# Graph convolution followed by three conditioned transformer layers over pairs

A Trainium2 kernel in raw Bass, and a series of changes to it. Each change is traced through the code, then its result is given.

A graph layer prepares the residual `xres`, and three transformer layers then walk eight pairs each, 24 steps in all. Each engine queue runs its own instruction stream; in `body(t, kind, front, back)` the attention of step t overlaps the front of step t + 1 (first norm, queries, keys, values, row maxima) and the back of step t - 1 (projection and MLP). PSUM holds three `lin` banks, four score banks `scb` and one `avb`, and exponentials pass through the eight `prob` slots. `USES` lists the uses of the `lin` banks in order; `Kind` turns a name into a bank and a count, the tensor queue waits on `free` before it takes a bank, and readers wait on `full`. `exped`, `av_full`, `av_free`, `mx_full` and `mx_free` order the scores, the ring and the maxima.

## The inputs

The reference program's inputs, by name, type and shape:

~~~text
x: float32 [16, 256, 256]
cond_1024: float32 [16, 256]
mask_BxSxSx11_ik0: int32 [16, 256, 256, 11]
mask_BxS_bf0: bool [16, 256]
L0_cond_W_self: float32 [256, 512]
L0_cond_b_self: float32 [256]
L0_cond_w_bias: float32 [11]
L0_cond_b_bias: float32 []
L0_cond_Wq: float32 [2, 256, 256]
L0_cond_bq: float32 [2, 256]
L0_cond_Wk: float32 [2, 256, 256]
L0_cond_bk: float32 [2, 256]
L0_cond_Wout: float32 [2, 16, 16, 256]
L0_cond_bout: float32 [2, 256]
L1_cond_g1_w: float32 [256, 256]
L1_cond_g1_b: float32 [256]
L1_cond_b1_w: float32 [256, 256]
L1_cond_b1_b: float32 [256]
L1_cond_a1_w: float32 [256, 256]
L1_cond_a1_b: float32 [256]
L1_cond_g2_w: float32 [256, 256]
L1_cond_g2_b: float32 [256]
L1_cond_b2_w: float32 [256, 256]
L1_cond_b2_b: float32 [256]
L1_cond_a2_w: float32 [256, 256]
L1_cond_a2_b: float32 [256]
L1_cond_ln1_g: float32 [256]
L1_cond_ln1_b: float32 [256]
L1_cond_ln2_g: float32 [256]
L1_cond_ln2_b: float32 [256]
L1_cond_qkv_w: float32 [256, 768]
L1_cond_qkv_b: float32 [768]
L1_cond_proj_w: float32 [256, 256]
L1_cond_proj_b: float32 [256]
L1_cond_fc1_w: float32 [256, 1024]
L1_cond_fc1_b: float32 [1024]
L1_cond_fc2_w: float32 [1024, 256]
L1_cond_fc2_b: float32 [256]
L2_cond_w_qkv: float32 [256, 768]
L2_cond_w_proj: float32 [256, 256]
L2_cond_b_proj: float32 [256]
L2_cond_w_fc1: float32 [256, 1024]
L2_cond_b_fc1: float32 [1024]
L2_cond_w_fc2: float32 [1024, 256]
L2_cond_b_fc2: float32 [256]
L2_cond_w_ada: float32 [256, 1536]
L2_cond_b_ada: float32 [1536]
L3_cond_w_adaln1: float32 [512, 256]
L3_cond_b_adaln1: float32 [512]
L3_cond_w_adaln2: float32 [512, 256]
L3_cond_b_adaln2: float32 [512]
L3_cond_wq: float32 [256, 256]
L3_cond_bq: float32 [256]
L3_cond_wk: float32 [256, 256]
L3_cond_bk: float32 [256]
L3_cond_wv: float32 [256, 256]
L3_cond_bv: float32 [256]
L3_cond_wo: float32 [256, 256]
L3_cond_bo: float32 [256]
L3_cond_w1: float32 [1024, 256]
L3_cond_b1: float32 [1024]
L3_cond_w2: float32 [256, 1024]
L3_cond_b2: float32 [256]
~~~

## The kernel

This version passes the check below. Parts that the changes do not touch are left out, as marked.

~~~python
from contextlib import ExitStack
import numpy as np
import concourse.bass as bass
from concourse import mybir
F32 = mybir.dt.float32
F32R = mybir.dt.float32r
BF16 = mybir.dt.bfloat16
I32 = mybir.dt.int32
ALU = mybir.AluOpType
ACT = mybir.ActivationFunctionType
AX_X = mybir.AxisListType.X
P = 128
B, N, D = 16, 256, 256
C = D // P
H, DH = 16, 16
HC = P // DH
PAIRS = B // 2
T = 2 * N
TILES = T // P
BT = N // P
LAYERS = 3
DFF = 1024
J = DFF // P
NK, L = 20, 11
NEG = -9000000000000000.0
EPS = 1e-5
QSCALE = DH ** -0.5
PARTS = 3
Q_PART = (0, 0, 1, 1, 0, 2)
K_PART = (0, 1, 0, 1, 2, 0)
KR = 16 * len(Q_PART)
KA = KR + 1
KM = KA + PARTS
BIG = 1e30
GH = 4
G = H // GH
RING = 8
GR = GH * NK
SC = 4
UNITS = 2 * H
W_CHUNK = 512
# ... lines 42 to 49 left out
    def use(self, name, step):
        bank, k = self.where[name]
        return bank, step * self.uses[bank] + self.before.get(bank, 0) + k
    def after(self, steps):
        banks = set(self.uses) | set(self.before)
        return {b: self.before.get(b, 0) + steps * self.uses.get(b, 0) for b in banks}
class Chain:
    def __init__(self, eng, sem, step, per_step, at=0):
        self.eng, self.sem, self.base, self.per_step, self.k = eng, sem, step * per_step, per_step, at
    def link(self, ins):
# ... lines 60 to 67 left out
def settle(eng, passed, n):
    if not isinstance(n, int):
        eng.sem_inc(passed)
def graph_layer(nc, ins, xres, mod_p0, mod_p3, ident, identb, scr_mask):
    with ExitStack() as ctx:
        def sb(name, shape, dt=F32):
            return ctx.enter_context(nc.sbuf_tensor("g_" + name, shape, dt))
        def sem(name):
            return ctx.enter_context(nc.semaphore("g_" + name))
        bank = [ctx.enter_context(nc.psum_tensor(f"g_bank{i}", [P, 512], F32)) for i in range(8)]
        NW = 7
        NU = TILES * 2
# ... lines 80 to 158 left out
        def pair_loop(eng, step):
            step(0, True)
            with eng.Fori(1, PAIRS) as n:
                step(n, False)
        block = ctx.enter_context(nc.Block())
        @block.sync
        def _(sp):
            for dst, src in ((cond[:], "cond"), (wq_self[:], "wq_self"), (ident[:], "ident"), (gbias[:], "gbias"),
                             (lab[:], "lab"), (sel8[:], "sel8"), (sel80[:], "sel80"), (ada_b[:], "ada_b"),
                             (ln_gb[:], "ln_gb"), (out_b[:], "out_b")):
                sp.dma_start(dst, ins[src]).then_inc(consts, 16)
            sp.dma_start(xres[:, 0], ins["x"][0]).then_inc(x_in[0], 16)
            sp.dma_start(adj[:], ins["adj"][0]).then_inc(adj_in, 16)
            for i in range(NW):
                if i >= 2:
                    sp.wait_ge(w_split, 2 * (i - 1))
                sp.dma_start(w_raw[:, i % 2], ins["gw"][i]).then_inc(raw_in[i % 2], 16)
            sp.dma_start(mask[(LAYERS - 1) * B:], ins["mask"]).then_inc(mask_in, 16)
            sp.wait_ge(mask_done, 2)
            sp.dma_start(scr_mask, mask_rows[:]).then_inc(mask_out, 16)
            for i in range(1, PAIRS):
                sp.dma_start(xres[:, i], ins["x"][i]).then_inc(x_in[i], 16)
            for layer in range(LAYERS):
                if layer:
                    sp.wait_ge(mod_ps, layer)
                w = (6 if layer < 2 else 4) * D
                sp.dma_start(ada_w[:, :, 0:w], ins[f"ada{layer}"]).then_inc(ada_in, 16)
            with sp.Fori(1, PAIRS) as n:
                sp.wait_ge(adj_used, 2 * n)
                sp.dma_start(adj[:], ins["adj"][n]).then_inc(adj_in, 16)
            sp.wait_ge(mask_out, 16)
# ... lines 190 to 296 left out
        def _(dve):
# ... lines 298 to 315 left out
            for layer in range(LAYERS):
# ... lines 317 to 333 left out
                def vector_of(mod, k):
                    return mod[:, layer * PAIRS:(layer + 1) * PAIRS, :, :, k].rearrange("p n b c -> p c (n b)")
                for ln in range(2):
                    a_out, b_out = (vector_of(mod_p3, 2 + k) if ln else vector_of(mod_p0, k) for k in range(2))
                    gate, gb = vector_of(mod_p3, 4 * ln), vector_of(mod_p3, 4 * ln + 1)
                    shift_v, scale_v, gate_v = modv[:, 3 * ln], modv[:, 3 * ln + 1], modv[:, 3 * ln + 2]
                    if layer == 0:
# ... lines 341 to 345 left out
                        link(v.tensor_tensor(b_out, modt[:], shift_v, ALU.add))
                    else:
                        link(v.tensor_scalar(a_out, scale_v, 1.0, None, ALU.add))
                        link(v.tensor_copy(b_out, shift_v))
                    link(v.tensor_copy(gate, gate_v))
                    ob = out_b[:, layer, ln].unsqueeze(2).to_broadcast([P, C, B])
                    last = v.tensor_tensor(gb, gate_v, ob, ALU.mult)
                    link(last) if ln == 0 else last.then_inc(mod_done, 1)
            dve.wait_ge(mod_done, LAYERS)
            def step(n, first):
# ... lines 356 to 378 left out
                for i in range(2 * C):
                    src, done = wait_full(dve, f"q{i}", n)
                    if i >= 2 or not first:
                        dve.wait_ge(q_lo_done, 2 * C * n + i - 1)
                    v.tensor_scalar(q_f[:, i % 2], src[:], gbias[:, 1 + i // C, i % C:i % C + 1], QSCALE,
# ... lines 384 to 403 left out
                for d in range(2):
                    src, done = wait_full(dve, f"v{d}", n)
                    last = v.tensor_tensor(vbd[:, d].rearrange("p b g (h r) -> p (b g) h r", h=GH),
                                           src[0:GR].rearrange("p (q h r) -> p q h r", h=GH, r=DH),
                                           sel80[:].unsqueeze(1).unsqueeze(3).to_broadcast([GR, 2 * G, GH, DH]), ALU.mult)
                    last.then_inc(done, 1)
                soft = Chain(dve, soft_chain, n, 3 * NU).link
# ... lines 411 to 414 left out
                for u in range(NU):
                    src, done = wait_full(dve, f"aff{u}", n)
                    if u >= 2:
                        dve.wait_ge(exped, NU * n + u - 1)
                    elif not first:
                        dve.wait_ge(exped, NU * n)
                    a = aff[:, u % 2]
# ... lines 422 to 439 left out
        def _(act):
            a = nc.scalar
            act.wait_ge(consts, 160)
            a.activation(cond_silu[:], cond[:], ACT.Silu).then_inc(silu, 1)
            act.wait_ge(mod_raw, 1)
            a.activation(modv[:, 2], modv[:, 2], ACT.Tanh).then_inc(mod_tanh, 1)
            a.activation(modv[:, 5], modv[:, 5], ACT.Tanh).then_inc(mod_tanh, 1)
            def step(n, first):
                if first:
                    act.wait_ge(x_in[0], 16)
                else:
                    for i in (0, 1):
                        act.wait_ge(full[i], uses.use(f"xt{i}", n - 1)[1] + 1)
                    act.wait_ge(nz_ready, n)
                a.copy(x_tok[:], xres[:, n]).then_inc(x_copied, 1)
                for c in range(C):
                    src, done = wait_full(act, f"xt{c}", n)
                    if c == 0 and not first:
                        for i in (6, 7):
                            act.wait_ge(full[i], uses.use(f"back{i - 6}", n - 1)[1] + 1)
                    a.copy(feat[:, c], src[:]).then_inc(done, 1)
                for oc in range(C):
                    act.wait_ge(free[3 + oc], uses.use(f"s{oc}", n)[1] + 1)
                    a.activation(st[:, oc], st[:, oc], ACT.Identity, bias=gbias[:, 0, oc:oc + 1]).then_inc(s_ready, 1)
                for u in range(NU):
                    act.wait_ge(shifted, NU * n + u + 1)
                    a.activation(e[:, u], aff[:, u % 2], ACT.Exp).then_inc(exped, 1)
                for i in range(2 * G):
                    src, done = wait_full(act, f"wt{i}", n)
                    a.copy(wt[:, i // G, i % G], src[0:GR]).then_inc(done, 1)
                for c in range(C):
                    act.wait_ge(free[2 + c], uses.use(f"out{c}", n)[1] + 1)
                    a.activation(feat[:, c], feat[:, c], ACT.Relu, bias=bout[:, c:c + 1]).then_inc(relu_out, 1)
            act.wait_ge(ready, 3)
            step(0, True)
            for i in range(1, PAIRS):
                act.wait_ge(x_in[i], 16)
            with act.Fori(1, PAIRS) as n:
                step(n, False)
        @block.gpsimd
        def _(pool):
            g = nc.gpsimd
            def split(hi, lo, src, sem_, base):
                settle(pool, passed, base)
                g.tensor_scalar(hi, src, 1.0, None, ALU.mult).then_inc(sem_, 1)
                pool.wait_ge(sem_, base + 1)
                g.tensor_tensor(lo, src, hi.bitcast(F32), ALU.subtract).then_inc(sem_, 1)
            def step(n, first):
                for c in range(C):
                    pool.wait_ge(free[c], uses.use(f"xt{c}", n)[1] + 1)
                    if c == 0 and not first:
                        pool.wait_ge(full[4], uses.use("s1", n - 1)[1] + 1)
                    split(f_hi[:, c], f_lo[:, c], feat[:, c], xt_split, 2 * C * n + 2 * c)
                if not first:
                    pool.wait_ge(full[1], uses.use("k", n - 1)[1] + 1)
                for c in range(C):
                    pool.wait_ge(s_ready, C * n + c + 1)
                    split(s_hi[:, c], s_lo[:, c], st[:, c], s_split, 2 * C * n + 2 * c)
                if not first:
                    pool.wait_ge(full[3], uses.use("v1", n - 1)[1] + 1)
                for k, part in enumerate((s_hi, s_lo)):
                    pool.wait_ge(s_split, 2 * C * (n + 1))
                    settle(pool, passed, n)
                    for c in range(C):
                        for b in range(2):
                            last = g.tensor_copy(s_rep[:, k, c, b].rearrange("p (h m) -> p h m", h=GH),
                                                 part[:, c, b * N:b * N + NK].unsqueeze(1).to_broadcast([P, GH, NK]))
                    last.then_inc(rep_ready, 1)
                for i in range(2 * C):
                    pool.wait_ge(q_hi_done, 2 * C * n + i + 1)
                    g.tensor_tensor(q_lo[:, i], q_f[:, i % 2], q_hi[:, i].bitcast(F32), ALU.subtract).then_inc(q_lo_done, 1)
                for u in range(NU):
                    pool.wait_ge(dens, NU * n + u + 1)
                    g.tensor_tensor(e[:, u], e[:, u], den[:, u].unsqueeze(2).to_broadcast([P, H, NK]),
                                    ALU.mult).then_inc(weights, 1)
            pair_loop(pool, step)
USES = ([("proj0", 0, "B"), ("proj1", 1, "B"), ("ln1_0", 2, "F"), ("ln1_1", 0, "F"), ("mr1", 1, "M"), ("xa0", 2, "B"),
         ("xa1", 0, "B"), ("qk0", 1, "F"), ("qk1", 2, "F"), ("qk2", 0, "F"), ("qk3", 1, "F"), ("v0", 2, "F"),
         ("ln2_0", 0, "B"), ("ln2_1", 1, "B"), ("otm0", 2, "O"), ("otm1", 0, "O"), ("v1", 1, "F"), ("otm2", 2, "O"),
         ("otm3", 0, "O"), ("ofm0", 1, "O"), ("fc1_0", 2, "B"), ("ofm1", 0, "O")]
        + [(f"fc1_{j}", 2, "B") for j in range(1, J)] + [("fc2_0", 0, "B"), ("fc2_1", 1, "B")]
        + [("mr0", 2, "N"), ("xb0", 2, "B"), ("xb1", 0, "B")])
def uses_of(parts):
    return [(name, bank) for name, bank, part in USES if part in parts]
def transformer_layers(nc, ins, xres, mod_p0, mod_p3, ident, identb, out_dram, scr_qk, scr_max, scr_mask):
    STEPS = LAYERS * PAIRS
    with ExitStack() as ctx:
        def sb(name, shape, dt=F32):
            return ctx.enter_context(nc.sbuf_tensor("t_" + name, shape, dt))
        def sem(name):
            return ctx.enter_context(nc.semaphore("t_" + name))
        def ps(name):
            return ctx.enter_context(nc.psum_tensor("t_" + name, [P, 512], F32))
        lin = [ps(f"lin{i}") for i in range(3)]
        scb = [ps(f"scb{i}") for i in range(SC)]
        avb = ps("avb")
        w0_hi = sb("w0_hi", [P, C, 3 * D], F32R)
        w0_lo = sb("w0_lo", [P, C, 3 * D], F32R)
        wp_hi = sb("wp_hi", [P, C, D], F32R)
        wp_lo = sb("wp_lo", [P, C, D], F32R)
        w1_hi = sb("w1_hi", [P, C, DFF], F32R)
        w1_lo = sb("w1_lo", [P, C, DFF], F32R)
        w2_hi = sb("w2_hi", [P, J, D], F32R)
# ... lines 543 to 602 left out
        class Kind:
            def __init__(self, banks, at):
                self.banks, self.at = banks, at
            def full(self, eng, name):
                i, k = self.banks.use(name, self.at)
                eng.wait_ge(full[i], k + 1)
                return lin[i], free[i]
            def read(self, eng, name):
                i, k = self.banks.use(name, self.at)
                eng.wait_ge(free[i], k + 1)
            def take(self, pe, name):
                i, k = self.banks.use(name, self.at)
                if not isinstance(k, int) or k > 0:
                    pe.wait_ge(free[i], k)
                return lin[i], full[i]
        PACKS = len(Q_PART) + len(K_PART) + 1
        PRE = Kind(prelude, 0)
        FST = Kind(first_, 0)
        LST = Kind(last_, 0)
        TAIL = Kind(tail_, 0)
        W0_CHUNKS, W3_CHUNKS = len(w0_in), len(w3_in)
        CHUNKS = W0_CHUNKS + W3_CHUNKS
        LATE = 2
        MAXES = [4] * (J - 1) + [2]
        MR_AFTER = sum(MAXES[:J - 1])
        def schedule(eng, prelude_, body, back, switch0, switch3):
            prelude_()
            body(0, FST, True, False)
            with eng.Fori(1, PAIRS - 1) as t:
                body(t, Kind(middle_, t - 1), True, True)
            with eng.Fori(1, LAYERS) as l:
                switch0(l)
                with eng.Fori(0, 2) as i:
                    t = l * PAIRS + i - 1
                    body(t, Kind(middle_, t - 1), True, True)
                switch3(l)
                with eng.Fori(0, PAIRS - 2) as i:
                    t = l * PAIRS + i + 1
                    body(t, Kind(middle_, t - 1), True, True)
            body(STEPS - 1, LST, False, True)
            back(STEPS - 1, TAIL)
        block = ctx.enter_context(nc.Block())
        @block.tensor
        def _(pe):
            def mmx(out, w_hi, w_lo, oc, hi, lo):
                o = slice(oc * P, (oc + 1) * P)
# ... lines 649 to 663 left out
            def ln1(kind, n, c):
                pe.wait_ge(xh0_ready, TILES * (n + 1))
                to_features(kind, f"ln1_{c}", xh0, c)
# ... lines 667 to 679 left out
            def max_scores(n, b, h):
# ... lines 681 to 683 left out
                if v >= SC:
                    pe.wait_ge(mx_free, UNITS * n + v - SC + 1)
                elif not isinstance(n, int) or n > 0:
                    pe.wait_ge(exped, UNITS * n + v - SC + 1)
                for i in range(BT):
                    mm = pe.matmul(scb[v % SC][:, i * N:(i + 1) * N], qp[b][0:KA, h, i * P:(i + 1) * P], kp[b][0:KA, h, :],
                                   start=True, stop=True)
                mm.then_inc(mx_full, 1)
            def max_rows(kind, n, b):
                pe.wait_ge(max_chain, 8 * n + 4 * b + 4)
                out, done = kind.take(pe, f"mr{b}")
                settle(pe, passed, n)
                out = out[0:PARTS * H, 0:N // 2].bitcast(BF16)
                for i in range(BT):
                    mm = pe.transpose(out[:, i * P:(i + 1) * P], mm_parts[:, i].rearrange("p k h -> p (k h)"), identb[:])
                mm.then_inc(done, 1)
            def exp_scores(t, u):
                b, h = u // H, u % H
                if h == 0:
                    pe.wait_ge(mrow_in[b], 16 * (t + 1))
                if u >= SC:
                    pe.wait_ge(exped, UNITS * t + u - SC + 1)
                else:
                    pe.wait_ge(mx_free, UNITS * (t + 1) + u - SC + 1)
                for i in range(BT):
                    mm = pe.matmul(scb[u % SC][:, i * N:(i + 1) * N], kp[b][:, h, i * P:(i + 1) * P], qp[b][:, h, :],
                                   start=True, stop=True)
                mm.then_inc(sc_full, 1)
            def attend(t, gg):
                b, g = gg // G, gg % G
                pe.wait_ge(exped, UNITS * t + GH * (gg + 1))
                if gg or not isinstance(t, int) or t > 0:
                    pe.wait_ge(av_free, 2 * G * t + gg)
                for i in range(BT):
                    for hh in range(GH):
                        mm = pe.matmul(avb[32 * hh:32 * hh + 32, 0:N], vaug[:, b * BT + i, g * GH + hh, :],
                                       prob[:, (gg * GH + hh) % RING, i * N:(i + 1) * N], start=(i == 0), stop=(i == BT - 1),
                                       skip_group_check=True)
                mm.then_inc(av_full, 1)
# ... lines 723 to 728 left out
            def o_features(kind, n, b):
# ... lines 730 to 736 left out
                mm.then_inc(done, 1)
            def project(kind, n, oc):
                pe.wait_ge(o_split, C * (n + 1))
                out, done = kind.take(pe, f"proj{oc}")
                mmx(out[:], wp_hi, wp_lo, oc, h0_hi, h0_lo).then_inc(done, 1)
# ... lines 742 to 745 left out
            def ln2(kind, n):
                pe.wait_ge(xh3_ready, TILES * (n + 1))
                for c in range(C):
                    to_features(kind, f"ln2_{c}", xh3, c)
            def fc1(kind, n, j):
                pe.wait_ge(h3_split, C * (n + 1))
                out, done = kind.take(pe, f"fc1_{j}")
                mmx(out[:], w1_hi, w1_lo, j, h3_hi, h3_lo).then_inc(done, 1)
            def fc2(kind, n, j):
                pe.wait_ge(gelu_split, J * n + j + 1)
                for oc in range(C):
                    i, k = kind.banks.use(f"fc2_{oc}", kind.at)
                    if j == 0:
                        kind.take(pe, f"fc2_{oc}")
# ... lines 760 to 769 left out
            def switch0(l):
                pe.wait_ge(w_split, 2 * (CHUNKS * l + W0_CHUNKS))
                settle(pe, passed, l)
            def switch3(l):
                pe.wait_ge(w_split, 2 * CHUNKS * (l + 1))
                settle(pe, passed, l)
            def maxes(n):
                left = iter([(b, h) for b in range(2) for h in range(H)])
                def some(k):
                    for _ in range(k):
                        max_scores(n, *next(left))
                return some
            def prelude_():
                switch0(0)
                pe.wait_ge(ready, 5)
                for c in range(C):
                    ln1(PRE, 0, c)
                for i in range(2 * C):
                    qk(PRE, 0, i)
                for b in range(2):
                    values(PRE, 0, b)
                some = maxes(0)
                some(MR_AFTER)
                max_rows(PRE, 0, 0)
                some(UNITS - MR_AFTER)
                switch3(0)
            def mlp(kind, n, extra):
                for j in range(J):
                    if j + 1 < J:
                        fc1(kind, n, j + 1)
                    extra(j, 0)
                    fc2(kind, n, j)
                    extra(j, 1)
                for i in range(2):
                    x_out_back(kind, n, i)
                extra(J, 0)
            def body(t, kind, front, back):
                slots = {}
                def at(u, f, *args):
                    slots.setdefault(u, []).append(lambda: f(kind, *args))
                if back:
                    for oc in range(C):
                        at(1 + oc, project, t - 1, oc)
                if front:
                    for c in range(C):
                        at(2 + c, ln1, t + 1, c)
                at(4, max_rows, t, 1)
                if back:
                    for i in range(2):
                        at(6 + i, x_mid_back, t - 1, i)
                if front:
                    for i in range(2 * C):
                        at(9 + 2 * i, qk, t + 1, i)
                    at(19, values, t + 1, 0)
                if back:
                    at(23, ln2, t - 1)
                for i in range(BT):
                    at(29 + i, o_tokens, t, i)
                for u in range(UNITS):
                    exp_scores(t, u)
                    if u % GH == 2 and u > GH:
                        attend(t, u // GH - 1)
                    for f in slots.get(u, []):
                        f()
                attend(t, 2 * G - 1)
                if front:
                    values(kind, t + 1, 1)
                for i in range(BT, TILES):
                    o_tokens(kind, t, i)
                o_features(kind, t, 0)
                if back:
                    fc1(kind, t - 1, 0)
                o_features(kind, t, 1)
                some = maxes(t + 1)
                if back:
                    def extra(j, k):
                        if front:
                            some(MAXES[j] // 2 if j < J else LATE)
                            if j == J - 2 and k == 1:
                                max_rows(kind, t + 1, 0)
                    mlp(kind, t - 1, extra)
                elif front:
                    some(MR_AFTER)
                    max_rows(kind, t + 1, 0)
                    some(UNITS - MR_AFTER)
            def back(t, kind):
                for oc in range(C):
                    project(kind, t, oc)
                for i in range(2):
                    x_mid_back(kind, t, i)
                ln2(kind, t)
                fc1(kind, t, 0)
                mlp(kind, t, lambda j, k: None)
            schedule(pe, prelude_, body, back, switch0, switch3)
        @block.vector
        def _(dve):
            v = nc.vector
            def norm_stats(x, k, n, st):
                settle(dve, passed, n)
                for i in range(TILES):
# ... lines 870 to 881 left out
            def front_norm(n):
                norm_stats(xres[:, n % PAIRS], 0, n, st0)
                normalise(xres[:, n % PAIRS], 0, n, rstd0, xh0, xh0_ready)
            def load_m0(n):
                v.tensor_copy(m0[:], mod_p0[:, n]).then_inc(m0_ready, 1)
            def load_m3(n):
                v.tensor_copy(m3[:], mod_p3[:, n]).then_inc(m3_ready, 1)
            def round_h0(kind, n):
                if not isinstance(n, int) or n > 1:
                    kind.full(dve, "proj1")
                for c in range(C):
# ... lines 893 to 909 left out
            def qk(kind, n, i):
                src, done = kind.full(dve, f"qk{i}")
                link = Chain(dve, qk_chain, n, 3 * 2 * C, 3 * i).link
                if not isinstance(n, int) or n > 0 or i >= 2:
                    dve.wait_ge(scr_in[i % 2], 16 * (2 * n + i // 2))
                    dve.wait_ge(part3, 2 * C * n + i - 1)
                p = parts[:, i % 2]
                last = v.tensor_scalar(qf[:], src[:], bias0[:, i:i + 1], QSCALE if i < C else 1.0, ALU.add, ALU.mult)
                last.then_inc(done, 1)
                kind.read(dve, f"qk{i}")
# ... lines 920 to 922 left out
            def values(kind, n, b):
                src, done = kind.full(dve, f"v{b}")
                if not isinstance(n, int) or n > 0:
                    dve.wait_ge(av_full, 2 * G * n - (0 if b else G))
                v.tensor_copy(vaug[:, b * BT:(b + 1) * BT, :, 0:DH],
                              src[:].rearrange("p (i h d) -> p i h d", i=BT, h=H)).then_inc(done, 1)
                kind.read(dve, f"v{b}")
            def row_max(n, b, h):
                u = b * H + h
                dve.wait_ge(mx_full, UNITS * n + u + 1)
                v.tensor_reduce(mx[:, :, h], scb[u % SC][:].rearrange("p (i k) -> p i k", i=BT), AX_X,
                                ALU.max).then_inc(mx_free, 1)
            def max_parts(n, b):
                dve.wait_ge(mx_free, UNITS * n + H * (b + 1))
                link = Chain(dve, max_chain, n, 8, 4 * b).link
                link(v.tensor_scalar(mm_parts[:, :, 0], mx[:], -1.0, None, ALU.mult))
# ... lines 939 to 941 left out
            def max_rows(kind, n, b):
                src, done = kind.full(dve, f"mr{b}")
                if b or not isinstance(n, int) or n > 0:
                    dve.wait_ge(mt_scr, 16 * (2 * n + b))
                v.tensor_copy(mt[:], src[0:PARTS * H, 0:N // 2].bitcast(BF16)).then_inc(done, 1)
# ... lines 947 to 953 left out
            def add_x(kind, name, n, i):
# ... lines 955 to 957 left out
                kind.read(dve, name)
            def split_weights(l, base, loaded, chunks):
                for k, (hi, lo) in enumerate(chunks):
                    dve.wait_ge(loaded[k], 16 * (l + 1))
                    v.tensor_copy(hi, prob[:, k % RING]).then_inc(w_split, 1)
                    dve.wait_ge(w_split, 2 * (CHUNKS * l + base + k) + 1)
                    v.tensor_tensor(lo, prob[:, k % RING], hi.bitcast(F32), ALU.subtract).then_inc(w_split, 1)
            def pieces(hi, lo):
                h, o = (x[:].rearrange("p a b -> p (a b)") for x in (hi, lo))
                return [(h[:, k:k + W_CHUNK], o[:, k:k + W_CHUNK]) for k in range(0, h.shape[1], W_CHUNK)]
# ... lines 968 to 974 left out
            def maxima(kind, n, units):
                for u in units:
                    row_max(n, u // H, u % H)
                    if u % H == H - 1:
                        max_parts(n, u // H)
                    if u == MR_AFTER - 1:
                        max_rows(kind, n, 0)
            def prelude_():
                v.memset(vaug[:, :, :, DH:], 1.0).then_inc(ready, 1)
                for b in range(2):
                    v.memset(kp[b][KR:KM], 1.0).then_inc(ready, 1)
                    v.memset(qp[b][KR:KA], 1.0).then_inc(ready, 1)
                front_norm(0)
                load_m0(0)
                switch0(0)
                round_h0(PRE, 0)
                for i in range(2 * C):
                    qk(PRE, 0, i)
                for b in range(2):
                    values(PRE, 0, b)
                front_norm(1)
                dve.wait_ge(bias_v_in, 16)
                switch3(0)
                maxima(PRE, 0, range(UNITS))
            def body(t, kind, front, back):
                if front:
                    load_m0(t + 1)
                if back:
                    load_m3(t - 1)
                if front:
                    round_h0(kind, t + 1)
                max_rows(kind, t, 1)
                if back:
                    for i in range(2):
                        add_x(kind, f"xa{i}", t - 1, i)
                    norm_stats(xres[:, (t - 1) % PAIRS], 1, t - 1, st3)
                if front:
                    for i in range(C):
                        qk(kind, t + 1, i)
                if back:
                    normalise(xres[:, (t - 1) % PAIRS], 1, t - 1, rstd3, xh3, xh3_ready)
                if front:
                    for i in range(C, 2 * C):
                        qk(kind, t + 1, i)
                    values(kind, t + 1, 0)
                if back:
                    round_h3(kind, t - 1)
                if front:
                    front_norm(t + 2)
                for i in range(BT):
                    o_norm(kind, t, i)
                if front:
                    values(kind, t + 1, 1)
                for i in range(BT, TILES):
                    o_norm(kind, t, i)
                o_out(kind, t)
                late = UNITS - LATE if back else UNITS
                if front:
                    maxima(kind, t + 1, range(late))
                if back:
                    for i in range(2):
                        add_x(kind, f"xb{i}", t - 1, i)
                if front:
                    maxima(kind, t + 1, range(late, UNITS))
            def back(t, kind):
                load_m3(t)
                for i in range(2):
                    add_x(kind, f"xa{i}", t, i)
                norm_stats(xres[:, t % PAIRS], 1, t, st3)
                normalise(xres[:, t % PAIRS], 1, t, rstd3, xh3, xh3_ready)
                round_h3(kind, t)
                for i in range(2):
                    add_x(kind, f"xb{i}", t, i)
            schedule(dve, prelude_, body, back, switch0, switch3)
        @block.scalar
        def _(act):
# ... lines 1051 to 1059 left out
            def ln1(kind, n):
                act.wait_ge(m0_ready, n + 1)
                if not isinstance(n, int) or n > 0:
                    act.wait_ge(h0_split, C * n)
                if not isinstance(n, int) or n > 1:
                    act.wait_ge(o_split, C * (n - 1))
                modulate(kind, ("ln1_0", "ln1_1"), h0, m0, 0, 1)
            def project(kind, n):
                act.wait_ge(m3_ready, n + 1)
                modulate(kind, ("proj0", "proj1"), h3, m3, 0, 1)
            def ln2(kind, n):
                for i in range(2):
                    kind.full(act, f"xa{i}")
                modulate(kind, ("ln2_0", "ln2_1"), h3, m3, 2, 3)
            def gelus(kind, n):
                for j in range(J):
                    src, done = kind.full(act, f"fc1_{j}")
                    if j >= 2:
                        act.wait_ge(gelu_split, J * n + j - 1)
# ... lines 1079 to 1082 left out
                act.wait_ge(h3_split, C * (n + 1))
                modulate(kind, ("fc2_0", "fc2_1"), h3, m3, 4, 5)
            def o_copy(t, gg):
                act.wait_ge(av_full, 2 * G * t + gg + 1)
                a.copy(oe[:, gg // G, gg % G], avb[:, 0:N]).then_inc(av_free, 1)
            def switch0(l):
                act.wait_ge(w_split, 2 * (CHUNKS * l + W0_CHUNKS))
            def switch3(l):
                act.wait_ge(w_split, 2 * CHUNKS * (l + 1))
            def prelude_():
                ln1(PRE, 0)
                switch3(0)
            def body(t, kind, front, back):
                for u in range(UNITS):
                    act.wait_ge(sc_full, UNITS * t + u + 1)
                    gg = u // GH
                    if gg >= 2 or not isinstance(t, int) or t > 0:
                        act.wait_ge(av_full, 2 * G * t + gg - 1)
                    a.activation(prob[:, u % RING], scb[u % SC][:], ACT.Exp).then_inc(exped, 1)
                    if u % GH == 3 and u > GH:
                        o_copy(t, gg - 1)
                    if back and u == 3:
                        project(kind, t - 1)
                    if front and u == 5:
                        ln1(kind, t + 1)
                    if back and u == 25:
                        ln2(kind, t - 1)
                o_copy(t, 2 * G - 1)
                if back:
                    gelus(kind, t - 1)
            def back(t, kind):
                project(kind, t)
                ln2(kind, t)
                gelus(kind, t)
            schedule(act, prelude_, body, back, switch0, switch3)
        @block.gpsimd
        def _(pool):
            g = nc.gpsimd
            def rest(lo, src, hi, done):
                g.tensor_tensor(lo, src, hi.bitcast(F32), ALU.subtract).then_inc(done, 1)
            def power(k, n, st, ready_):
                pool.wait_ge(st, (2 * TILES + 1) * (n + 1))
                g.tensor_tensor(rstd[:, k], var[:, k], mhalf[:], ALU.pow).then_inc(ready_, 1)
            def front_h0(kind, n):
                for c in range(C):
                    pool.wait_ge(h0_rounded, C * n + c + 1)
                    rest(h0_lo[:, c], h0[:, c], h0_hi[:, c], h0_split)
            def third(kind, n, i):
                pool.wait_ge(qk_chain, 3 * 2 * C * n + 3 * (i + 1))
                g.tensor_tensor(parts[:, i % 2, 2], qr[:, i % 2], parts[:, i % 2, 1], ALU.subtract).then_inc(part3, 1)
            def back_o(kind, n):
                for c in range(C):
                    pool.wait_ge(o_rounded, C * n + c + 1)
                    rest(h0_lo[:, c], h0[:, c], h0_hi[:, c], o_split)
            def back_ln2(kind, n):
                for c in range(C):
                    pool.wait_ge(h3_rounded, C * n + c + 1)
                    rest(h3_lo[:, c], h3[:, c], h3_hi[:, c], h3_split)
            def back_gelu(kind, n, chunks):
                for j in chunks:
                    kind.read(pool, f"fc1_{j}")
                    if j >= 2:
                        pool.wait_ge(fc2_read, (J - 1) * n + j - 1)
                    rest(g_lo[:, j % 2], gl[:, j % 2], g_hi[:, j % 2], gelu_split)
            def switch0(l):
                pass
            def switch3(l):
                pass
            def prelude_():
                g.memset(mhalf[:], -0.5).then_inc(half_ready, 1)
                pool.wait_ge(half_ready, 1)
                power(0, 0, st0, rstd0)
                front_h0(PRE, 0)
                for i in range(2 * C):
                    third(PRE, 0, i)
                power(0, 1, st0, rstd0)
            def body(t, kind, front, back):
                if front:
                    front_h0(kind, t + 1)
                if back:
                    power(1, t - 1, st3, rstd3)
                if front:
                    for i in range(2 * C):
                        third(kind, t + 1, i)
                if back:
                    back_ln2(kind, t - 1)
                if front:
                    power(0, t + 2, st0, rstd0)
                if back:
                    back_gelu(kind, t - 1, range(2))
                back_o(kind, t)
                if back:
                    back_gelu(kind, t - 1, range(2, J))
            def back(t, kind):
                power(1, t, st3, rstd3)
                back_ln2(kind, t)
                back_gelu(kind, t, range(J))
            schedule(pool, prelude_, body, back, switch0, switch3)
        @block.sync
        def _(sp):
            def load_weights(l, base, loaded):
                for k, done in enumerate(loaded):
                    if k >= RING:
                        sp.wait_ge(w_split, 2 * (CHUNKS * l + base + k - RING + 1))
                    sp.dma_start(prob[:, k % RING], ins["tw"][l, :, base + k]).then_inc(done, 16)
            def switch0(l):
                if not isinstance(l, int):
                    sp.wait_ge(part3, 2 * C * PAIRS * l)
                    sp.wait_ge(av_full, 2 * G * (PAIRS * l - 1))
                sp.dma_start(bias0[:], ins["tbias"][l, :, 0:2 * C]).then_inc(bias0_in, 16)
                load_weights(l, 0, w0_in)
            def switch3(l):
                if not isinstance(l, int):
                    sp.wait_ge(av_full, 2 * G * (PAIRS * l + 1))
                    load_weights(l, W0_CHUNKS, w3_in)
                    sp.wait_ge(gelu_split, J * PAIRS * l)
                else:
                    sp.wait_ge(w_split, 2 * W0_CHUNKS)
                    load_weights(l, W0_CHUNKS, w3_in)
                sp.dma_start(bias3[:], ins["tbias"][l, :, 3 * C:]).then_inc(bias3_in, 16)
            def scratch(n):
                for i in range(2 * C):
                    if i == 0 and (not isinstance(n, int) or n > 0):
                        for b in range(2):
                            sp.wait_ge(pack_in[b], 16 * PACKS * n)
# ... lines 1208 to 1210 left out
            def pack(n, b):
                for r in range(2):
                    sp.wait_ge(scr_in[r], 16 * 2 * (n + 1))
                if not isinstance(n, int) or n > 0:
                    sp.wait_ge(sc_full, UNITS * n - (0 if b else H))
                for side, dst, which in ((0, qp[b], Q_PART), (1, kp[b], K_PART)):
                    for j, part in enumerate(which):
# ... lines 1218 to 1221 left out
            def max_rows(kind, n, b):
                kind.read(sp, f"mr{b}")
                sp.dma_start(scr_max[b], mt[:]).then_inc(mt_scr, 16)
                sp.wait_ge(mt_scr, 16 * (2 * n + b + 1))
                sp.dma_start(qp[b][KA:KM], scr_max[b].rearrange("(k h) t -> k h t", k=PARTS)).then_inc(mrow_in[b], 16)
# ... lines 1227 to 1230 left out
            def prelude_():
                switch0(0)
                sp.dma_start(bias_v[:], ins["bias_v"]).then_inc(bias_v_in, 16)
                sp.wait_ge(ready, 5)
                pair_in(PRE, 0)
                switch3(0)
                max_rows(PRE, 0, 0)
            def store(kind, pair):
                for i in range(2):
                    kind.read(sp, f"xb{i}")
                sp.dma_start(out_dram[pair], xres[:, pair]).then_inc(outs, 16)
            def body(t, kind, front, back):
                if not front:
                    for pair in range(PAIRS - 2):
                        store(Kind(middle_, STEPS - 3), pair)
                max_rows(kind, t, 1)
                if front:
                    pair_in(kind, t + 1)
                    max_rows(kind, t + 1, 0)
            def back(t, kind):
                store(LST, PAIRS - 2)
                store(kind, PAIRS - 1)
                sp.wait_ge(outs, 16 * PAIRS)
            schedule(sp, prelude_, body, back, switch0, switch3)
def build(nc, ins, out_dram):
    with ExitStack() as ctx:
        def sb(name, shape, dt=F32):
            return ctx.enter_context(nc.sbuf_tensor(name, shape, dt))
# ... lines 1259 to 1263 left out
        scr_qk = nc.dram_tensor("scr_qk", (2, PARTS, D, T), BF16, kind="Internal").ap()
        scr_max = nc.dram_tensor("scr_max", (2, PARTS * H, N), BF16, kind="Internal").ap()
        scr_mask = nc.dram_tensor("scr_mask", (LAYERS * B, N), BF16, kind="Internal").ap()
        graph_layer(nc, ins, xres, mod_p0, mod_p3, ident, identb, scr_mask)
        transformer_layers(nc, ins, xres, mod_p0, mod_p3, ident, identb, out_dram, scr_qk, scr_max, scr_mask)
def kernel(**a):
    import concourse.bacc as bacc
    from concourse.bass_utils import run_bass_kernel_spmd
    def arr(name):
        return np.asarray(a[name])
    def rows(w):
        return np.asarray(w).reshape(-1, P, w.shape[-1]).transpose(1, 0, 2)
    def cols(v, k=C):
        return np.asarray(v).reshape(k, P).T
# ... lines 1278 to 1288 left out
    def m1(k):
        return arr(f"L1_cond_{k}")
    def m2(k):
        return arr(f"L2_cond_{k}")
    def m3(k):
        return arr(f"L3_cond_{k}")
# ... lines 1295 to 1313 left out
    sel8 = np.kron(np.eye(HC, dtype=f32), np.ones((DH, 1), f32))
    sel80 = np.kron(np.eye(GH, dtype=f32), np.ones((NK, 1), f32))
    inputs = {"x": x, "mask": arr("mask_BxS_bf0"), "adj": adj, "cond": cols_of(arr("cond_1024")), "wq_self": rows(w_self[:, D:].T), "gw": gw, "gbias": gbias,
              "lab": lab, "sel8": sel8, "sel80": sel80, "ident": np.eye(P, dtype=f32), "ada0": ada[0], "ada1": ada[1],
# ... lines 1318 to 1320 left out
    ins = {k: nc.dram_tensor(f"in_{k}", v.shape, mybir.dt.from_np(v.dtype), kind="ExternalInput").ap()
           for k, v in inputs.items()}
    out = nc.dram_tensor("out_x", (PAIRS, P, TILES, D), F32, kind="ExternalOutput").ap()
# ... lines 1324 to 1327 left out
def cols_of(cond):
    return cond.T.reshape(C, P, B).transpose(1, 0, 2)
~~~

## The check

Each version is built for the chip and then run in the instruction-level simulator with its race detector on. The run must end, and the outputs must be finite and agree with the reference within bounds. A version can fail by a data race (a PSUM bank conflict among them), a semaphore race, a deadlock, NaN or inf, wrong values, a read of memory that it has not written, or a refusal by the build. The simulator fills memory that was never written with NaN and refuses most reads of bytes that still belong to an earlier tile.

## Change 1, to the kernel above

~~~diff
--- before.py
+++ after.py
@@ -827,7 +827,7 @@
                     at(29 + i, o_tokens, t, i)
                 for u in range(UNITS):
                     exp_scores(t, u)
-                    if u % GH == 2 and u > GH:
+                    if u % GH == 1 and u > GH:
                         attend(t, u // GH - 1)
                     for f in slots.get(u, []):
                         f()
~~~

The change makes the tensor queue call `attend(t, u // GH - 1)` after the scores of the second unit of each group rather than the third. Two things are to be checked: whether the `exped` and `av_free` counts that `attend` waits for can be reached with only the scores issued by then, and whether each `prob` ring slot it reads holds its own group's exponentials until it has finished.

With `GH = 4` the condition holds at u = 5, 9, ..., 29, so `attend(t, gg)` follows `exp_scores` of unit 4gg + 5. It waits for `exped` at 32t + 4gg + 4, reached with unit 4gg + 3, and for `av_free` at 8t + gg, supplied for gg > 0 by `o_copy(t, gg - 1)` right after that unit and for gg = 0 by the preceding step's last `o_copy`. That copy needs `attend(t, gg - 1)`, four units earlier. The scalar `project`, `ln1` and `ln2` follow units 3, 5 and 25; their tensor halves sit in slots 1 to 3 and 23, ahead of the first `attend` that needs a unit behind them (u = 9 and u = 29). Issued scores therefore suffice.

Group gg fills four slots, (4gg + hh) mod 8, and the `exped` count covers all four. Group gg + 2 overwrites them only after `av_full` reaches 8t + gg + 1. The last matmul of `attend(t, gg)` raises that, and the Trainium skill's "TensorE: Matmul & The Clock Gate" states that matmuls complete in program order. Across steps, groups 0 and 1 wait for 8(t + 1) - 1 and 8(t + 1), the counts of groups 6 and 7. Each slot holds its own group until it has been read.

Verdict: it passes the check.

Result: the version passed the check.

## Change 2, to the kernel above

~~~diff
--- before.py
+++ after.py
@@ -809,7 +809,7 @@
                     slots.setdefault(u, []).append(lambda: f(kind, *args))
                 if back:
                     for oc in range(C):
-                        at(1 + oc, project, t - 1, oc)
+                        at(oc, project, t - 1, oc)
                 if front:
                     for c in range(C):
                         at(2 + c, ln1, t + 1, c)
~~~

The change moves the two `project` calls of the tensor queue from slots 1 and 2 of `body` to slots 0 and 1. Two things are to be checked: whether `o_split` and the release of `xb1`'s bank can arrive without any later tensor instruction, and whether the order in which the tensor queue takes the `lin` banks still matches `USES`.

`project` for pair t - 1 waits for `o_split` at `C * (n + 1)` = 2t. Those increments come from the pool queue's `back_o` in the preceding body, which follows that pair's `o_features` calls, both ahead of that body's `mlp`, and two chunks of `back_gelu`, whose `fc1` calls that body has issued too. Bank 0 was last taken by `xb1`, read by the vector queue after `maxima(kind, t + 1, range(late))`, which is 30 row maxima. The tensor queue issues 28 + 2 of them before `x_out_back`, so the release needs nothing from the new body. At t = 1 the earlier use is `ofm1`, also already issued. `proj1` follows `fc2_1` on bank 1, which the scalar `gelus` reads before the new step's units (at t = 1 it follows `ofm0`, already issued). Neither wait needs a later tensor instruction.

The takes on bank 0 are now `proj0` in slot 0, `ln1_1` in 3, `xa1` in 7, `qk2` in 13. Bank 1 goes `proj1` in slot 1, `mr1` in 4, `qk0` in 9, `qk3` in 15; bank 2 goes `ln1_0` in 2, `xa0` in 6, `qk1` in 11. `USES` lists each bank in that order. Slot 3 needs `proj0` released after unit 3, whose scores precede slot 3.

Verdict: it passes the check.

Result: the version passed the check.

## Change 3, on top of change 1

~~~diff
--- before.py
+++ after.py
@@ -517,8 +517,8 @@
          ("xa1", 0, "B"), ("qk0", 1, "F"), ("qk1", 2, "F"), ("qk2", 0, "F"), ("qk3", 1, "F"), ("v0", 2, "F"),
          ("ln2_0", 0, "B"), ("ln2_1", 1, "B"), ("otm0", 2, "O"), ("otm1", 0, "O"), ("v1", 1, "F"), ("otm2", 2, "O"),
          ("otm3", 0, "O"), ("ofm0", 1, "O"), ("fc1_0", 2, "B"), ("ofm1", 0, "O")]
-        + [(f"fc1_{j}", 2, "B") for j in range(1, J)] + [("fc2_0", 0, "B"), ("fc2_1", 1, "B")]
-        + [("mr0", 2, "N"), ("xb0", 2, "B"), ("xb1", 0, "B")])
+        + [(f"fc1_{j}", 2, "B") for j in range(1, J - 1)] + [("fc2_0", 0, "B"), ("fc2_1", 1, "B")]
+        + [("mr0", 2, "N"), (f"fc1_{J - 1}", 2, "B"), ("xb0", 2, "B"), ("xb1", 0, "B")])
 def uses_of(parts):
     return [(name, bank) for name, bank, part in USES if part in parts]
 def transformer_layers(nc, ins, xres, mod_p0, mod_p3, ident, identb, out_dram, scr_qk, scr_max, scr_mask):
@@ -623,8 +623,8 @@
         W0_CHUNKS, W3_CHUNKS = len(w0_in), len(w3_in)
         CHUNKS = W0_CHUNKS + W3_CHUNKS
         LATE = 2
-        MAXES = [4] * (J - 1) + [2]
-        MR_AFTER = sum(MAXES[:J - 1])
+        MR_J = J - 3
+        MR_AFTER = 2 + 4 * MR_J
         def schedule(eng, prelude_, body, back, switch0, switch3):
             prelude_()
             body(0, FST, True, False)
@@ -809,7 +809,7 @@
                     slots.setdefault(u, []).append(lambda: f(kind, *args))
                 if back:
                     for oc in range(C):
-                        at(1 + oc, project, t - 1, oc)
+                        at(oc, project, t - 1, oc)
                 if front:
                     for c in range(C):
                         at(2 + c, ln1, t + 1, c)
@@ -844,8 +844,13 @@
                 if back:
                     def extra(j, k):
                         if front:
-                            some(MAXES[j] // 2 if j < J else LATE)
-                            if j == J - 2 and k == 1:
+                            if j < J - 1:
+                                some(2 if j or k else 0)
+                            elif j == J - 1 and k:
+                                some(UNITS - 2 - 4 * (J - 2) - LATE)
+                            elif j == J:
+                                some(LATE)
+                            if j == MR_J and k == 1:
                                 max_rows(kind, t + 1, 0)
                     mlp(kind, t - 1, extra)
                 elif front:
@@ -1101,9 +1106,9 @@
                     a.activation(prob[:, u % RING], scb[u % SC][:], ACT.Exp).then_inc(exped, 1)
                     if u % GH == 3 and u > GH:
                         o_copy(t, gg - 1)
-                    if back and u == 3:
+                    if back and u == 2:
                         project(kind, t - 1)
-                    if front and u == 5:
+                    if front and u == 4:
                         ln1(kind, t + 1)
                     if back and u == 25:
                         ln2(kind, t - 1)
@@ -1138,8 +1143,8 @@
                 for c in range(C):
                     pool.wait_ge(h3_rounded, C * n + c + 1)
                     rest(h3_lo[:, c], h3[:, c], h3_hi[:, c], h3_split)
-            def back_gelu(kind, n, chunks):
-                for j in chunks:
+            def back_gelu(kind, n):
+                for j in range(J):
                     kind.read(pool, f"fc1_{j}")
                     if j >= 2:
                         pool.wait_ge(fc2_read, (J - 1) * n + j - 1)
@@ -1168,15 +1173,13 @@
                     back_ln2(kind, t - 1)
                 if front:
                     power(0, t + 2, st0, rstd0)
-                if back:
-                    back_gelu(kind, t - 1, range(2))
                 back_o(kind, t)
                 if back:
-                    back_gelu(kind, t - 1, range(2, J))
+                    back_gelu(kind, t - 1)
             def back(t, kind):
                 power(1, t, st3, rstd3)
                 back_ln2(kind, t)
-                back_gelu(kind, t, range(J))
+                back_gelu(kind, t)
             schedule(pool, prelude_, body, back, switch0, switch3)
         @block.sync
         def _(sp):
~~~

The change issues `mr0` earlier, lists `fc1_7` after it in `USES`, respreads the maxima, moves `project` and the scalar queue's `project` and `ln1` one unit earlier, and runs all of `back_gelu` after `back_o`. Two things are to be checked: whether bank 2 is taken in the order `USES` lists, and whether `back_o` can finish without any `gelu_split` increment that now follows it.

Pass j of `mlp` calls `fc1` for j + 1 before `extra`, and `MR_J` is 5. Bank 2 is thus taken by `fc1_6`, then `mr0`, then `fc1_7` in pass 6, as `USES` lists them. The take of `fc1_7` needs `mr0` copied by the vector queue, which does so after 22 row maxima (`MR_AFTER`). The tensor queue has issued 2 + 4 * 5 = 22 by then, and `max_parts` for b = 0 ran at unit 15. Passes 6 and 7 add four each, making 30 before `x_out_back`, and `LATE` adds two. The order holds and each take can be met.

`back_o` for step t waits for `o_rounded` of that step. Both `o_features` calls precede `mlp`, and `fc2` of chunk 0 is the first tensor call there to wait for `gelu_split`. The `fc1` call between them needs `back_ln2`, which stays earlier on the pool queue. `back_o` can therefore finish first.

The tensor `project` in slots 0 and 1 precedes scores 2, and `ln1` in slots 2 and 3 precedes scores 4, so the moved scalar calls find their banks filled.

Verdict: it passes the check.

Result: the version passed the check.

## Change 4, to the kernel above

~~~diff
--- before.py
+++ after.py
@@ -517,8 +517,8 @@
          ("xa1", 0, "B"), ("qk0", 1, "F"), ("qk1", 2, "F"), ("qk2", 0, "F"), ("qk3", 1, "F"), ("v0", 2, "F"),
          ("ln2_0", 0, "B"), ("ln2_1", 1, "B"), ("otm0", 2, "O"), ("otm1", 0, "O"), ("v1", 1, "F"), ("otm2", 2, "O"),
          ("otm3", 0, "O"), ("ofm0", 1, "O"), ("fc1_0", 2, "B"), ("ofm1", 0, "O")]
-        + [(f"fc1_{j}", 2, "B") for j in range(1, J)] + [("fc2_0", 0, "B"), ("fc2_1", 1, "B")]
-        + [("mr0", 2, "N"), ("xb0", 2, "B"), ("xb1", 0, "B")])
+        + [(f"fc1_{j}", 2, "B") for j in range(1, J - 1)] + [("fc2_0", 0, "B"), ("fc2_1", 1, "B")]
+        + [("mr0", 2, "N"), (f"fc1_{J - 1}", 2, "B"), ("xb0", 2, "B"), ("xb1", 0, "B")])
 def uses_of(parts):
     return [(name, bank) for name, bank, part in USES if part in parts]
 def transformer_layers(nc, ins, xres, mod_p0, mod_p3, ident, identb, out_dram, scr_qk, scr_max, scr_mask):
~~~

The change lists the last `fc1` use of bank 2 after `mr0` in `USES` and leaves every queue's code alone. Two things are to be checked: whether every reader of `mr0` and `fc1_7` waits for the `full` or `free` count of its own use, and whether the tensor queue's `mlp` takes bank 2 for those two uses in the order that `USES` lists.

`gelus` names its bank through `kind.full(act, f"fc1_{j}")` and `back_gelu` through `kind.read(pool, f"fc1_{j}")`; the vector and sync `max_rows` both name `f"mr{b}"`. All look the name up in `self.banks.use`. Let B be bank 2's count at the start of a middle step: `fc1_6` is use B + 12, `mr0` is now B + 13 and `fc1_7` B + 14. Every reader waits for its own use.

The tensor queue's pass 6 of `mlp` calls `fc1(kind, n, j + 1)` for `fc1_7` first; `max_rows` comes at its end, under `j == J - 2 and k == 1`. The take of `fc1_7` therefore waits for `free` at B + 14, while releases through `fc1_6` give B + 13. The missing release belongs to `mr0`: the vector queue's `max_rows` copies it once `full` reaches B + 14. `full` stands at B + 13, because the `mr0` transposes are queued behind the stalled take. The scalar `gelus` waits for `fc1_7` at B + 15. The tensor queue waits for a release that only its own later instruction can bring, so from the first middle step everything stops.

Verdict: it deadlocks.

Result: the version deadlocked.

~~~text
DeadlockException: Deadlock detected!
simulate(): machine quiescent with 18 timeline(s) still parked — deadlock:
  Core 0: ACT waits for PE, PE waits for ACT.
  The program has branches, so an instruction said to be still to come may never run.
  Core 0: ACT is stuck at I-8093 (RegisterAlu, just before kernel.py:1081): t_lin_full2 (Sem163) is 23 and must be >= 25. PE I-2469 (Matmult, kernel.py:655) adds 1 on each pass of its loop, and PE is stuck in that loop at I-3140; 69 more instructions would add to it.
  Core 0: PE is stuck at I-3140 (Matmult, kernel.py:65): t_lin_free2 (Sem166) is 23 and must be >= 24. ACT I-7838 (Activation, kernel.py:1057) adds 1 on 
~~~

## Change 5, on top of change 3

~~~diff
--- before.py
+++ after.py
@@ -517,8 +517,8 @@
          ("xa1", 0, "B"), ("qk0", 1, "F"), ("qk1", 2, "F"), ("qk2", 0, "F"), ("qk3", 1, "F"), ("v0", 2, "F"),
          ("ln2_0", 0, "B"), ("ln2_1", 1, "B"), ("otm0", 2, "O"), ("otm1", 0, "O"), ("v1", 1, "F"), ("otm2", 2, "O"),
          ("otm3", 0, "O"), ("ofm0", 1, "O"), ("fc1_0", 2, "B"), ("ofm1", 0, "O")]
-        + [(f"fc1_{j}", 2, "B") for j in range(1, J - 1)] + [("fc2_0", 0, "B"), ("fc2_1", 1, "B")]
-        + [("mr0", 2, "N"), (f"fc1_{J - 1}", 2, "B"), ("xb0", 2, "B"), ("xb1", 0, "B")])
+        + [(f"fc1_{j}", 2, "B") for j in range(1, J)] + [("fc2_0", 0, "B"), ("fc2_1", 1, "B")]
+        + [("mr0", 2, "N"), ("xb0", 2, "B"), ("xb1", 0, "B")])
 def uses_of(parts):
     return [(name, bank) for name, bank, part in USES if part in parts]
 def transformer_layers(nc, ins, xres, mod_p0, mod_p3, ident, identb, out_dram, scr_qk, scr_max, scr_mask):
~~~

The change restores the `USES` order in which all `fc1` uses of bank 2 precede `mr0`, leaving the queues' code as it is. Two things are to be checked: whether the tensor queue issues `fc1_7` and `mr0` in the order that `USES` gives them on bank 2, and whether the `full` and `free` counts their readers wait for belong to their own tiles.

`MR_J = J - 3` is 5, so in the version it starts from `max_rows` runs at the end of pass 5 of `mlp`, after `fc1_6`; `fc1_7` is called at the start of pass 6. Let B be bank 2's count at the start of a middle step. The restored list makes `fc1_6` use B + 12, `fc1_7` B + 13 and `mr0` B + 14. With 22 maxima issued, `max_chain` lets `max_rows` through to its take, which waits for `free` at B + 14. Releases through `fc1_6` give only B + 13. The next one belongs to `fc1_7`, read by the scalar `gelus` once `full` reaches B + 14; `full` stands at B + 13, and the matmuls of `fc1_7` are behind the stalled take. The tensor queue waits on its own later call.

The readers name `fc1_7` and `mr0` through `Kind`, so their counts are those of the restored uses: `full` at B + 14 for `gelus` and at B + 15 for the vector `max_rows`. No increment is mistaken for another, since the stall comes before either tile is written. Scalar, pool, vector and sync queues wait behind it, and the first middle step never ends.

Verdict: it deadlocks.

Result: the version deadlocked.

~~~text
DeadlockException: Deadlock detected!
simulate(): machine quiescent with 5 timeline(s) still parked — deadlock:
  Core 0: ACT waits for PE, PE waits for ACT.
  The program has branches, so an instruction said to be still to come may never run.
  Core 0: ACT is stuck at I-8093 (RegisterAlu, just before kernel.py:1086): t_lin_full2 (Sem163) is 23 and must be >= 24. PE I-2469 (Matmult, kernel.py:655) adds 1 on each pass of its loop, and PE is stuck in that loop at I-3134; 69 more instructions would add to it.
  Core 0: PE is stuck at I-3134 (EventSemaphore, just before kernel.py:698): t_lin_free2 (Sem166) is 23 and must be >= 24. ACT I-7833 (Activation, kernel.py:1062) adds 1 on each pass of its loop, and ACT is stuck in that loop at I-8093; 69 more instructions would add to it.
[cut]
~~~
